# A change to a kernel

A Trainium2 kernel in raw Bass. Each change is traced through the code before it is run; then its result is given, and at the end why.

## The inputs

From the reference program:

~~~python
kernel_name = 'mk_metaformer_d4_conv_nchw128_r4_93643e'
~~~

The reference program's inputs, by name, type and shape:

~~~text
x: float32 [8, 32, 16, 16]
L0_conv_Wq: float32 [32, 32]
L0_conv_bq: float32 [32]
L0_conv_Wk: float32 [32, 32]
L0_conv_bk: float32 [32]
L0_conv_Wv: float32 [32, 32]
L0_conv_bv: float32 [32]
L0_ffn_router_w: float32 [32, 8]
L0_ffn_router_b: float32 [8]
L0_ffn_expert_w: float32 [8, 32, 32]
L0_ffn_expert_b: float32 [8, 32]
L1_conv_W: float32 [32, 32, 3, 3]
L1_ffn_gate_w: float32 [16, 32]
L1_ffn_gate_b: float32 [16]
L1_ffn_weight1: float32 [16, 33, 128]
L1_ffn_weight2: float32 [16, 129, 32]
L2_conv_Wv: float32 [32, 32]
L2_conv_bv: float32 [32]
L2_conv_Wom: float32 [32, 108]
L2_conv_bom: float32 [108]
L2_conv_Wo: float32 [32, 32]
L2_conv_gamma: float32 [32]
L2_conv_beta: float32 [32]
L2_conv_Wc: float32 [32, 32]
L2_ffn_router_w: float32 [32, 8]
L2_ffn_router_b: float32 [8]
L2_ffn_expert_w: float32 [8, 32, 32]
L2_ffn_expert_b: float32 [8, 32]
L3_conv_Wk: float32 [32, 32]
L3_conv_bk: float32 [32]
L3_conv_Wq: float32 [32, 32]
L3_conv_bq: float32 [32]
L3_conv_Wv: float32 [32, 32]
L3_conv_bv: float32 [32]
L3_conv_Wu: float32 [32, 32]
L3_conv_bu: float32 [32]
L3_conv_pos_enc: float32 [4, 3969]
L3_ffn_gate_w: float32 [16, 32]
L3_ffn_gate_b: float32 [16]
L3_ffn_weight1: float32 [16, 33, 128]
L3_ffn_weight2: float32 [16, 129, 32]
~~~

## The kernel

This version passes the check below. Parts that the changes do not touch are left out, as marked.

~~~python
import concourse.bass as bass
from concourse import mybir
from contextlib import ExitStack
B, C, HH, WW = 8, 32, 16, 16
NPIX = HH * WW
P = 128
B4 = P // C
NBH = B // B4
NT = B * NPIX // P
F = NT * C
E8 = 8
E16, HID = 16, 128
HEADS, HC = 4, 8
G, CG, K9 = 4, 8, 9
NA, NR = 2, 9
GP = G // 2
PADW = HH + 2
KG = K9 * G
COLS = 2 * CG * NR
HYN = KG * NR
# ... lines 21 to 23 left out
VALS = 2 * B4 * CG
PIECES = ((0, 0), (0, 1), (1, 0), (1, 1), (0, 2), (1, 2))
HXN = K9 * NPIX
LXW = 96
BIG = 1e30
NEG = -3e38
TURNED = 8
# ... lines 31 to 37 stand in the diff
GROUPS3 = 8
ON_ACT = 2
SHARED = 7
D_TAPS, A_TAPS = (0, 2, 4, 6, 8), (1, 3, 5)
TAPS = (0, 1, 2, SHARED, 4, 3, 6, 5, 8)
# ... lines 43 to 47 left out
def columns(spec):
    at, out = 0, {}
    for name, n in spec:
        out[name] = at
        at += n
# ... lines 53 to 59 stand in the diff
WA_SPEC = [("q0", 128), ("k0", 128), ("v0", 128), ("bq0", 1), ("bk0", 1), ("bv0", 32)]
WA, NWA = columns(WA_SPEC)
WB_SPEC = [("r0", 32), ("rb0", E8), ("ew0", B4 * 256), ("eb0", 512),
# ... lines 63 to 69 stand in the diff
WD_SPEC = [("q1", 128), ("k1", 128), ("v1", 128), ("bq1", 1), ("bk1", 1), ("bv1", 32), ("u1", 128),
           ("bu1", 32), ("rel", 2 * HEADS * NPIX),
           ("gw1", 256), ("gb1", 1), ("w11", E16 * HID), ("w21", E16 * C), ("b21", E16)]
WD, NWD = columns(WD_SPEC)
def metaformer(nc, x_in, cst_in, wa_in, wb_in, wc_in, wd_in, out):
    fp32 = mybir.dt.float32
    ALU, ACT, AX = mybir.AluOpType, mybir.ActivationFunctionType, mybir.AxisListType
    with ExitStack() as ctx:
        widths = {}
        def sb(name, cols, parts=P):
            t = ctx.enter_context(nc.sbuf_tensor(name, [parts, cols], fp32))
# ... lines 81 to 90 left out
        sem = lambda name: ctx.enter_context(nc.semaphore(name))
        XT, XN, XNC, YC = sb("XT", F), sb("XN", F), sb("XNC", F), sb("YC", F)
        SQ = sb("SQ", F)
        XC = sb("XC", F)
        cst, wa, wb, wc, wd = sb("cst", NCST), sb("wa", NWA), sb("wb", NWB), sb("wc", NWC), sb("wd", NWD)
        s16, mean, var, sd, rstd = (sb(n, NT) for n in ("s16", "mean", "var", "sd", "rstd"))
        QC, VT = sb("QC", HEADS * F), sb("VT", F)
        SM = sb("SM", 3 * 512)
        mx, nm, rs, den, e0 = (sb(n, 64) for n in ("mx", "nm", "rs", "den", "e0"))
        bqh = sb("bqh", HEADS)
# ... lines 101 to 110 left out
        ACC, D2 = sb("ACC", F), sb("D2", F)
# ... lines 112 to 118 left out
        c1, c2 = sb("c1", 4), sb("c2", 4)
        base = sb("base", 2 * 3 * KG)
        OM = sb("OM", 3 * B * 2 * KG)
        LX, LY, MM = ((OM, t * B * 2 * KG) for t in range(3))
# ... lines 123 to 128 left out
        SMT = sb("SMT", F)
# ... lines 130 to 132 left out
        psum = ctx.enter_context(nc.psum_tensor("bank", [P, 8 * 512], fp32))
# ... lines 134 to 140 left out
        bank = [Bank(i) for i in range(8)]
# ... lines 142 to 145 left out
        def cv(name, n, c=0, p0=0, np_=P):
            return cst[p0:p0 + np_, CST[name] + c:CST[name] + c + n]
        ident = cv("ident", 128)
        head_s = sem("head_loaded")
        x_in_s, cst_s, wa_s, wb_s, wc_s, wd_s, out_s = (
# ... lines 151 to 156 stand in the diff
            sem(n) for n in ("q_done", "k_done", "v_done", "qc_ready", "keys_ready", "vt_ready", "bqh_ready"))
        act_keys_ready = sem("act_keys_ready")
        scored, nm_ready, p_ready, pt_done, pts_ready, av_done = (
            sem(n) for n in ("scored", "nm_ready", "p_ready", "pt_done", "pts_ready", "av_done"))
        yg_ready, yg_turned = sem("yg_ready"), sem("yg_turned")
        kc_ready, vm_ready, scored3, nm3_ready, p3_ready, pt3_done, pts3_dve, pts3_act = (
            sem(n) for n in ("kc_ready", "vm_ready", "scored3", "nm3_ready", "p3_ready", "pt3_done", "pts3_dve", "pts3_act"))
        av3_done, yv_ready, yv_turned = (sem(n) for n in ("av3_done", "yv_ready", "yv_turned"))
        pad_asked, pad_ready = sem("pad_asked"), sem("pad_ready")
        att_ready, att_turned, attc_ready, u_done = (
            sem(n) for n in ("att_ready", "att_turned", "attc_ready", "u_done"))
        routed, gate_ready, ex_ready, expert_done, expert_used = (
            sem(n) for n in ("routed", "gate_ready", "ex_ready", "expert_done", "expert_used"))
        halved = sem("halved")
        pa_set, h_turned, ht_ready = sem("pa_set"), sem("h_turned"), sem("ht_ready")
        gw_ready, gw_turned, gwt_ready, bias_done, bias_ready, xt_biased = (
            sem(n) for n in ("gw_ready", "gw_turned", "gwt_ready", "bias_done", "bias_ready", "xt_biased"))
        xp_ready, dsum_ready, box_ready, pool_chain, l2_done, d2_ready, l2_ready, lo_ready, lo_turned = (
            sem(n) for n in ("xp_ready", "dsum_ready", "box_ready", "pool_chain", "l2_done", "d2_ready", "l2_ready",
                             "lo_ready", "lo_turned"))
        d_ready, d_used, a_ready, a_used = (
            sem(n) for n in ("d_ready", "d_used", "a_ready", "a_used"))
        ec_logits, ec_max, ec_exp, g_ready, g_turned, gt_ready, pooled, pa_ready = (
            sem(n) for n in ("ec_logits", "ec_max", "ec_exp", "g_ready", "g_turned", "gt_ready", "pooled", "pa_ready"))
        h_done, h_ready, o_done, oc_ready, oc_turned, ob_ready, ec_out = (
            sem(n) for n in ("h_done", "h_ready", "o_done", "oc_ready", "oc_turned", "ob_ready", "ec_out"))
        om_done, om_used, val_done, val_used, lxa_ready, xw_ready, lxa_clear = (
            sem(n) for n in ("om_done", "om_used", "val_done", "val_used", "lxa_ready", "xw_ready", "lxa_clear"))
        def pointed(turn, b):
            return 3 * turn + (1 if b == 0 else 2 if b < B4 else 3)
# ... lines 187 to 193 stand in the diff
        bnv_ready, bsd_ready, yc_ready, wc_done = (sem(n) for n in ("bnv_ready", "bsd_ready", "yc_ready", "wc_done"))
        fin_turned, fin_ready = sem("fin_turned"), sem("fin_ready")
        block = ctx.enter_context(nc.Block())
        def after(eng, s, value):
            if not isinstance(value, int) or value > 0:
                eng.wait_ge(s, value)
        @block.sync
        def _(sp):
# ... lines 202 to 207 left out
            sp.dma_start(wc[:, :], wc_in).then_inc(wc_s, 16)
# ... lines 209 to 215 left out
        def _(pool):
# ... lines 217 to 227 left out
            by_trio = lambda t, col: view(t, col, [[NR, 3], [3 * NR, 3 * G], [1, NR]])
# ... lines 229 to 243 left out
            def pairs(turn, b, half):
# ... lines 245 to 247 left out
                pool.tensor_tensor(second, second, first, ALU.add).then_inc(paired, 1)
            def last(turn, b, half):
                i = B * turn + b
                pool.wait_ge(prod_used, IMQ * i + 5 + half)
                pool.wait_ge(paired, 4 * i + 1 + half)
                second, third = (view(prd(i, half), t * TRIO, [[1, TRIO // GP]]) for t in (1, 2))
                pool.tensor_tensor(second, second, third, ALU.add).then_inc(paired, 1)
            def top2(turn):
                for s in range(NT // 2):
# ... lines 257 to 259 left out
                    if s == 4:
                        pool.wait_ge(bias_ready, turn + 1)
                        pool.tensor_tensor(XT[:, :], XT[:, :], SQ[:, :], ALU.add).then_inc(xt_biased, 1)
            pool.wait_ge(pa_set, 2)
            top2(0)
            links = [0]
            def add(out, a, b, op=ALU.add):
                links[0] += 1
                pool.tensor_tensor(out, a, b, op).then_inc(pool_chain, 1)
                pool.wait_ge(pool_chain, links[0])
# ... lines 270 to 279 left out
            add(inner(SQP), inner(XP), inner(XP), ALU.mult)
# ... lines 281 to 285 left out
            box = view(YC, 0, [[NPIX, NBH], [WW, HH], [1, WW]])
# ... lines 287 to 301 left out
            pool.memset(view(VM, 0, [[1, HEADS * F]]), 0.0).then_inc(km_clear, 1)
# ... lines 303 to 306 left out
        def _(act):
            tables = [0]
            def table(func):
                act.activation(spare[:, tables[0]:tables[0] + 1], cv("one", 1), func)
                tables[0] += 1
# ... lines 312 to 317 stand in the diff
                if padded:
                    act.wait_ge(pool_set, 2)
                for bh in range(NBH):
                    act.wait_ge(xn_turned, NBH * n + bh + 1)
                    src = bank[NORM_BANKS[n] if bh else 0]
                    if padded:
                        ins = act.activation(view(XP, bh * PADW * PADW + PADW + 1, [[PADW, HH], [1, WW]]),
                                             view(src, 0, [[WW, HH], [1, WW]]), ACT.Copy)
                    else:
                        ins = act.activation(XNC[:, bh * NPIX:(bh + 1) * NPIX], src[:, 0:NPIX], ACT.Copy)
                ins.then_inc(xp_ready if padded else xnc_ready, 1)
                if then is not None:
                    table(then)
            def keys(w, bias, clear):
                act.wait_ge(km_clear, clear)
                act.wait_ge(k_done, clear)
                for bh in range(NBH):
                    for b4 in range(B4 - ACT_KEYS[clear - 1], B4):
                        act.activation(view(KM, (bh * B4 + b4) * NPIX, [[1, NPIX]], C * b4, C),
                                       view(bank[0], bh * NPIX, [[1, NPIX]], C * b4, C), ACT.Identity,
                                       bias=view(w, bias, [[1, 1]], C * b4, C)).then_inc(act_keys_ready, 1)
            def attend(first, steps):
                for s in range(first, first + steps + 4):
                    if s < first + steps:
                        act.wait_ge(nm_ready, s + 1)
                        for j in range(2):
                            u = 2 * (s - first) + j
                            at = (s % 3) * 512 + j * 256
                            ins = act.activation(SM[:, at:at + 256], SM[:, at:at + 256], ACT.Exp, scale=-1.0,
                                                 bias=nm[:, u:u + 1], accum_out=rs[:, u:u + 1])
                        ins.then_inc(p_ready, 1)
                    if s - 4 >= first and s % 4 == 3:
                        gr = s // 4 - 1
                        act.wait_ge(av_done, gr + 1)
                        act.activation(view(YG, (gr - first // 4) * NPIX, [[1, NPIX]]), bank[1 + 2 * (gr % 2)][:, 0:NPIX],
                                       ACT.Copy).then_inc(yg_ready, 1)
            def top2(turn):
# ... lines 355 to 357 left out
                act.activation(GT[:, 0:P], bank[6][:, 0:P], ACT.Copy).then_inc(gwt_ready, 1)
                act.wait_ge(bias_done, turn + 1)
                act.activation(SQ[:, :], bank[7][:, :], ACT.Copy).then_inc(bias_ready, 1)
            def expert_choice(turn):
                act.wait_ge(ec_max, turn + 1)
                act.activation(PB[:, :], MK[:, :], ACT.Exp, bias=nm[:, 0:1], accum_out=rs[:, 0:1]).then_inc(ec_exp, 1)
                table(ACT.Gelu)
                act.wait_ge(g_turned, turn + 1)
                act.activation(GT[:, :], bank[2][:, 0:NPIX], ACT.Copy).then_inc(gt_ready, 1)
                act.wait_ge(pooled, turn + 1)
                act.wait_ge(pa_set, 2 * turn + 1)
                act.activation(view(PA, 0, [[1, B], [C, E16]], n=C), view(bank[3], 0, [[E16, B], [1, E16]], n=C),
                               ACT.Copy).then_inc(pa_ready, 1)
# ... lines 371 to 373 left out
                act.activation(view(HT, 0, [[1, F]]), bank[6][:, :], ACT.Copy).then_inc(ht_ready, 1)
# ... lines 375 to 380 left out
            act.activation(QC[:, 0:F], bank[1][:, :], ACT.Identity, bias=wa[:, WA["bq0"]:WA["bq0"] + 1]).then_inc(qc_ready, 1)
# ... lines 382 to 390 left out
            def distances(i):
                k = 0
                for n, (tap, j) in enumerate(UNITS):
# ... lines 394 to 398 left out
                    act.activation(view(RINGS, slot, [[NPIX, NBH], [WW, HH], [1, WW]]),
                                   view(XP, tap // 3 * PADW + tap % 3, [[PADW * PADW, NBH], [PADW, HH], [1, WW]]),
                                   ACT.Abs, scale=-1.0, bias=view(wb, w_at, [[1, 1]])).then_inc(a_ready, 1)
# ... lines 402 to 407 left out
            act.activation(D2[:, :], D2[:, :], ACT.Sqrt).then_inc(l2_ready, 1)
# ... lines 409 to 411 left out
            def points_out(i):
                act.wait_ge(t_done, i + 1)
                after(act, sel_done, 9 * (i - 1))
                act.activation(view(LXT, i % 2 * NPIX, [[1, NPIX]], n=LXW), bank[7][0:LXW, 0:NPIX],
                               ACT.Copy).then_inc(lxt_ready, 1)
            def rows_hat(i):
# ... lines 418 to 421 left out
                act.activation(hy, hy, ACT.Relu, scale=-1.0, bias=cv("one", 1)).then_inc(hy_ready, 1)
            def hats(i, t):
                if i > 1:
                    act.wait_ge(prod_done, IMQ * (i - 2) + 2 * t + 2)
                hx = i % 2 * HXN + 3 * t * NPIX
                act.wait_ge(sel_done, 9 * i + 3 * t + 3)
                act.activation(view(HX, hx, [[NPIX, 3], [1, NPIX]]), view(bank[4], 0, [[512, 3], [1, NPIX]]), ACT.Abs,
                               bias=cv("mx", 1)).then_inc(abs_done, 1)
# ... lines 430 to 439 stand in the diff
                    i = B * turn + b
                    if b == 0:
                        points_out(i)
                        rows_hat(i)
                    hats(i, 0)
                    if b > 1:
                        rows_hat(i)
                    hats(i, 1)
                    if b + 1 < B:
                        points_out(i + 1)
# ... lines 450 to 469 stand in the diff
            act.wait_ge(q_done, 2)
            act.wait_ge(bqh_ready, 1)
            def heads(h):
                act.activation(QC[:, h * F:(h + 1) * F], bank[7][:, :], ACT.Identity, scale=cv("hm", 1, h),
                               bias=bqh[:, h:h + 1]).then_inc(qc_ready, 1)
            def probabilities(s):
                act.wait_ge(nm3_ready, s + 1)
                for j in range(2):
                    u, at = 2 * s + j, s % 6 * 512 + j * 256
                    ins = act.activation(view(SM3, at, [[1, 256]]), view(SM3, at, [[1, 256]]), ACT.Exp, scale=-1.0,
                                         bias=nm[:, u:u + 1], accum_out=rs[:, u:u + 1])
# ... lines 481 to 483 left out
            for gr in range(GROUPS3):
                for i in range(4):
# ... lines 486 to 488 left out
                    if gr == 5 and i == 0:
                        act.wait_ge(av3_done, 4)
                        act.activation(view(YV, 0, [[1, NPIX]]), values3_bank[:, 0:NPIX], ACT.Copy).then_inc(yv_ready, 1)
# ... lines 492 to 494 left out
                act.activation(view(PTS, s % TURNED * 512, [[1, 512]]), turned3_bank[s % 3][:, :], ACT.Copy).then_inc(pts3_act, 1)
            act.wait_ge(av3_done, 8)
            act.activation(view(YV, NPIX, [[1, NPIX]]), values3_bank[:, NPIX:F], ACT.Copy).then_inc(yv_ready, 1)
            act.wait_ge(att_turned, 1)
            act.activation(YC[:, :], bank[1][:, :], ACT.Copy).then_inc(attc_ready, 1)
# ... lines 500 to 502 left out
        def _(dve):
            links = [0]
            def link(ins):
                links[0] += 1
                ins.then_inc(dve_chain, 1)
                dve.wait_ge(dve_chain, links[0])
            def tiles(t, col=0):
                return view(t, col, [[C, NT], [1, C]])
            def per_tile(t):
                return view(t, 0, [[1, NT], [0, C]])
            def norm(n):
                half = NT // 2
# ... lines 515 to 537 stand in the diff
                    dve.tensor_tensor(of(XN, bh), of(XN, bh), per_tile(rstd, bh), ALU.mult).then_inc(xn_ready, 1)
                dve.wait_ge(xn_ready, NBH * (n + 1))
            def keys(w, bias, clear):
                dve.wait_ge(km_clear, clear)
                for b in range(B):
# ... lines 543 to 545 left out
                    dve.tensor_scalar(view(KM, b * NPIX, [[1, NPIX]], C * b4, C),
                                      view(bank[0], bh * NPIX, [[1, NPIX]], C * b4, C),
                                      view(w, bias, [[1, 1]], C * b4, C), None, ALU.add).then_inc(keys_ready, 1)
            def attend(first, steps, l3):
                for s in range(first, first + steps + 2):
                    if s < first + steps:
# ... lines 552 to 554 left out
                        for j in range(2):
                            u = 2 * r + j
                            at = (s % 3) * 512 + j * 256
                            if l3:
                                add = view(wd, WD["rel"] + (j * HEADS + r % HEADS) * NPIX, [[1, NPIX]])
                            else:
                                add = cv("mask", NPIX, j * NPIX)
                            start = -NEG if l3 else cv("floor", 1, j)
# ... lines 563 to 570 left out
            def top2(turn, rb, w):
                by_e = lambda t: view(t, 0, [[E8, NT], [1, E8]])
                one = lambda t: view(t, 0, [[1, NT], [0, E8]])
# ... lines 574 to 578 left out
                dve.tensor_tensor(by_e(LG), by_e(LG), one(s16), ALU.subtract).then_inc(gate_ready, 1)
# ... lines 580 to 594 left out
                dve.tensor_tensor(by_e(GW), by_e(GW), one(mean), ALU.mult).then_inc(gw_ready, 1)
                dve.wait_ge(gw_ready, turn + 1)
                def weighted(s):
                    dve.wait_ge(expert_done, turn * 8 + s + 1)
                    dve.tensor_tensor(view(PR, (s % 3) * 512, [[256, 2], [E8, C], [1, E8]]),
                                      view(bank[2 + s % 4], 0, [[256, 2], [E8, C], [1, E8]]),
                                      view(GW, (s // 4 * 8 + s % 4) * E8, [[4 * E8, 2], [0, C], [1, E8]]), ALU.mult).then_inc(expert_used, 1)
# ... lines 602 to 611 left out
            def expert_choice(turn, w, at):
# ... lines 613 to 615 left out
                dve.tensor_scalar(nm[:, 0:1], mx[:, 0:1], -1.0, None, ALU.mult).then_inc(ec_max, 1)
# ... lines 617 to 621 left out
                dve.scalar_tensor_tensor(GX[:, :], MK[:, :], 0.0, PB[:, :], ALU.is_lt, ALU.mult).then_inc(g_ready, 1)
# ... lines 623 to 627 left out
                dve.tensor_tensor(view(OB, 0, [[C, B], [1, C]]), view(bank[6], 0, [[0, B], [1, C]]),
                                  view(cst, CST["ecmask"], [[1, B], [0, C]]), ALU.mult).then_inc(ob_ready, 1)
# ... lines 630 to 650 left out
            link(dve.tensor_tensor(by_unit(e0), by_unit(e0), view(cst, CST["npad"], [[0, 2], [1, 2], [0, 4]]), ALU.mult))
# ... lines 652 to 683 left out
            dve.tensor_scalar(D2[:, :], D2[:, :], 1e-12, None, ALU.max).then_inc(d2_ready, 1)
# ... lines 685 to 688 left out
            dve.scalar_tensor_tensor(ACC[:, :], ACC[:, :], -1.0, D2[:, :], ALU.mult, ALU.subtract).then_inc(lo_ready, 1)
# ... lines 690 to 698 left out
            link(dve.tensor_tensor(view(base, 0, [[3 * KG, 2], [1, 3 * KG]]), view(cst, CST["geo"], [[3 * KG, 2], [1, 3 * KG]]),
                                   view(wc, WC["bom"], [[0, 2], [1, 3 * KG]]), ALU.add))
            def offsets(turn, n):
                half = n % 2
                bk, col, b, count = ((bank[4 + half], 0, 0, 1), (bank[half], 3 * KG, 1, B4 - 1), (bank[half], 0, B4, B4))[n // 2]
                dve.wait_ge(om_done, 6 * turn + n + 1)
                dve.tensor_tensor(view(OM, (2 * b + half) * KG, [[2 * B * KG, 3], [2 * KG, count], [1, KG]]),
                                  view(bk, col, [[KG, 3], [3 * KG, count], [1, KG]]),
                                  view(base, half * 3 * KG, [[KG, 3], [0, count], [1, KG]]), ALU.add).then_inc(om_used, 1)
                dve.wait_ge(om_used, 6 * turn + n + 1)
            def points(b, count):
# ... lines 710 to 717 left out
                dve.scalar_tensor_tensor(lxa[1], twelves(AM), BIG, twelves(LX), ALU.mult, ALU.add).then_inc(lxa_ready, 1)
            def values(turn, bh):
                dve.wait_ge(val_done, NBH * turn + bh + 1)
                dve.tensor_tensor(view(VB, bh * B4 * COLS, [[NR, VALS], [1, NR]]), view(bank[2], 0, [[1, VALS], [VALS, NR]]),
                                  view(wc, WC["bval"], [[1, VALS], [0, NR]]), ALU.add).then_inc(val_used, 1)
            def sample(i, t, half):
# ... lines 724 to 727 left out
                dve.tensor_tensor(view(prd(i, half), t * TRIO, [[3 * COLS, GP], [6 * NR, CG], [1, 6 * NR]]),
                                  view(bank[q % 2 * 2], 0, [[512, GP], [6 * NR, CG], [1, 6 * NR]]),
                                  view(HY, (i % 2 * 2 + half) * HYN + t * 3 * G * NR, [[6 * NR, GP], [0, CG], [1, 6 * NR]]),
                                  ALU.mult).then_inc(prod_used, 1)
            def sums(i, half, part):
                bh, b4 = divmod(i % B, B4)
                at = bh * NPIX + half * P + b4 * C
                if part == 2:
                    dve.wait_ge(paired, 4 * i + 3 + half)
                    ins = dve.tensor_reduce(view(SMT, at, [[1, C // 2]]),
                                            view(prd(i, half), TRIO, [[3 * NR, C // 2], [1, 3 * NR]]), AX.X, ALU.add)
                    if half:
                        ins.then_inc(smp_ready, 1)
                    return
                c = C // 2 + part * (C // 4)
                dve.wait_ge(prod_used, IMQ * i + 5 + half)
                dve.wait_ge(paired, 4 * i + 1 + half)
                dve.tensor_reduce(view(SMT, at + c, [[1, C // 4]]),
                                  view(prd(i, half), TRIO + c * 3 * NR, [[3 * NR, C // 4], [TRIO, 2], [1, 3 * NR]]), AX.XY,
                                  ALU.add)
            def deform(turn):
                offsets(turn, 0)
                offsets(turn, 1)
                if turn == 0:
                    dve.wait_ge(lxa_clear, 1)
                points(0, 1)
                offsets(turn, 2)
                offsets(turn, 3)
                values(turn, 0)
                points(1, B4 - 1)
                offsets(turn, 4)
                offsets(turn, 5)
                for b in range(B):
                    i = B * turn + b
                    for u in range(IMQ):
                        sample(i, *divmod(u, 2))
                        if b:
                            sums(i - 1, *PIECES[u])
                        if b == 0 and u == 1:
                            points(B4, B4)
                        if b == 1 and u == 0:
                            values(turn, 1)
# ... lines 770 to 793 stand in the diff
            dve.wait_ge(wd_s, 16)
            dve.tensor_scalar(bqh[:, :], cv("hm", HEADS), wd[:, WD["bq1"]:WD["bq1"] + 1], None, ALU.mult)\
               .then_inc(bqh_ready, 1)
            dve.wait_ge(k_done, 2)
            dve.tensor_scalar(view(KC, 0, [[1, F]]), bank[6][:, :], wd[:, WD["bk1"]:WD["bk1"] + 1], None, ALU.add).then_inc(kc_ready, 1)
            dve.wait_ge(v_done, 2)
            dve.wait_ge(km_clear, 2)
            by_head = lambda t, o, step: view(t, o, [[HC, HEADS], [step, NT], [1, HC]])
            dve.tensor_tensor(view(VM, 0, [[F + HC, HEADS], [C, NT], [1, HC]]), by_head(bank[5], 0, C),
                              by_head(wd, WD["bv1"], 0), ALU.add).then_inc(vm_ready, 1)
            def extremes(s):
                h, i = s // 4 % HEADS, s % 4
                dve.wait_ge(scored3, s + 1)
                after(dve, pt3_done, s - 5)
                for j in range(2):
                    u, at = 2 * s + j, s % 6 * 512 + j * 256
                    ins = dve.tensor_tensor_reduce(view(SM3, at, [[1, 256]]), scores3_bank[i][:, j * 256:j * 256 + 256],
                                                   view(wd, WD["rel"] + (j * HEADS + h) * NPIX, [[1, NPIX]]),
# ... lines 812 to 844 left out
        def _(pe):
            def turn4(dst, src, s):
                for g in range(4):
                    ins = pe.transpose(dst[:, g * P:(g + 1) * P], src[:, g * P:(g + 1) * P], ident)
                ins.then_inc(s, 1)
            def keep_warm(bk, count):
                for _ in range(count):
                    pe.matmul(bk[:, 0:P], ident, ident, start=True, stop=True)
# ... lines 853 to 861 left out
            def w_(t, at, n=P, p0=0, np_=P):
                return t[p0:p0 + np_, at:at + n]
            def project(turn, t, at, banks, spare_bank):
                pe.wait_ge(xnc_ready, {0: 1, 1: 6}[turn])
                pe.matmul(banks[0][:, :], w_(t, at["k"]), XNC[:, :], start=True, stop=True).then_inc(k_done, 1)
                pe.matmul(banks[1][:, :], w_(t, at["q"]), XNC[:, :], start=True, stop=True).then_inc(q_done, 1)
# ... lines 868 to 921 left out
            def top2(turn, w, at, nx):
                pe.wait_ge(xnc_ready, nx)
# ... lines 924 to 927 left out
                for s in range(NT // 2):
# ... lines 929 to 936 left out
                    if s == 3:
                        keep_warm(bank[7], FILL_GATES)
                        pe.wait_ge(gw_ready, turn + 1)
                        pe.transpose(bank[6][:, 0:P], GW[:, :], ident).then_inc(gw_turned, 1)
# ... lines 941 to 943 left out
            def expert_choice(turn, w, at, nx):
                pe.wait_ge(xnc_ready, nx)
# ... lines 946 to 964 left out
                for e in range(E16):
                    q, j = divmod(e, 4)
                    ins = pe.matmul(bank[4][C * j:C * (j + 1), q * HID:(q + 1) * HID], view(PA, e * C, [[1, C]], n=C + 1),
                                    w[0:C + 1, at["w1"] + e * HID:at["w1"] + (e + 1) * HID], start=True, stop=True,
                                    skip_group_check=True)
# ... lines 970 to 980 left out
                pe.transpose(bank[6][:, 0:C], OC[:, :], cst[0:C, CST["ident"]:CST["ident"] + C]).then_inc(oc_turned, 1)
# ... lines 982 to 1006 left out
            def sums(i):
                kd = ka = 0
                for n, (tap, j) in enumerate(UNITS):
# ... lines 1010 to 1017 left out
                    pe.matmul(bank[2][32 * j:32 * j + 32, :], cv(rep, 32, 28 - 4 * i), RINGS[:, slot:slot + F],
                              start=(i == 0 and tap == TAPS[0]), stop=(i == 7 and tap == TAPS[-1]),
                              skip_group_check=True).then_inc(used, 1)
            def dot(tap):
                pe.matmul(bank[5][:, :], w_(wb, WB["w9"] + tap * P), tap_of(XP, tap), start=(tap == 0), stop=False)
            for i, dots in enumerate(((0,), (1, 2), (3,), (4,), (5, 6), (7,), (8,), ())):
# ... lines 1024 to 1026 left out
                if i == 6:
                    pe.wait_ge(box_ready, 1)
                    pe.matmul(bank[5][:, :], cv("nhalf", P), YC[:, :], start=False, stop=True).then_inc(l2_done, 1)
                    pe.wait_ge(dsum_ready, 1)
                    pe.matmul(bank[2][:, :], cv("nrep", P), SQ[:, :], start=False, stop=False, skip_group_check=True)
                    pe.matmul(bank[2][0:64, :], cv("nrep", 64), tap_of(XP, SHARED), start=False, stop=False,
                              skip_group_check=True)
# ... lines 1034 to 1039 left out
            def turn_points(turn, b):
# ... lines 1041 to 1043 left out
                for half in range(2):
                    ins = pe.transpose(bank[7][0:LXW, half * P:(half + 1) * P], view(LXA, (b * 2 + half) * LXW, [[1, LXW]]), ident)
                ins.then_inc(t_done, 1)
            def spread(turn, k):
# ... lines 1048 to 1050 left out
                for quad in range(3):
                    pe.matmul(bank[4 + quad][:, 0:NPIX], cv("select", P, t * P, 32 * quad, 32),
                              view(LXT, i % 2 * NPIX, [[1, NPIX]], 32 * quad, 32), start=True, stop=True).then_inc(sel_done, 1)
            def products(turn, n):
# ... lines 1055 to 1064 left out
                for k3 in range(3):
                    for gp in range(GP):
                        ins = pe.matmul(view(bank[q % 2 * 2 + gp], k3 * NR, [[3 * NR, 2 * CG], [1, NR]]),
                                        view(HX, b % 2 * HXN + (3 * t + k3) * NPIX + half * P, [[1, P]], 64 * gp, 64),
                                        view(VB, b * COLS, [[NR, 2 * CG], [1, NR]], 64 * gp, 64),
                                        start=True, stop=True, skip_group_check=True)
# ... lines 1071 to 1076 stand in the diff
                              w_(wc, WC["om"] + at, count * 3 * KG), start=True, stop=True).then_inc(om_done, 1)
                def values(bh, first, end):
                    pe.wait_ge(xw_ready, NBH * turn + bh + 1)
                    for r in range(first, end):
                        for g in range(G):
                            ins = pe.matmul(view(bank[2], VALS * r, [[1, VALS]], 32 * g, 32),
                                            view(XW, (bh * NR + r) * NA * WW, [[1, NA * WW]]),
                                            w_(wc, WC["val"] + VALS * g, VALS), start=True, stop=True, skip_group_check=True)
                    if end == NR:
# ... lines 1086 to 1092 left out
                values(0, 4, NR)
# ... lines 1094 to 1102 left out
                for n in range(IMQ * B):
                    products(turn, n)
                    if n in spread_at:
                        spread(turn, spread_at[n])
                    if n in points_at:
                        turn_points(turn, points_at[n])
# ... lines 1109 to 1135 stand in the diff
            pe.wait_ge(wd_s, 16)
            project(1, wd, {"q": WD["q1"], "k": WD["k1"], "v": WD["v1"]}, (bank[6], bank[7], bank[5]), bank[4])
            def scores3(gr):
                bh, h = divmod(gr, HEADS)
                if bh == 0:
# ... lines 1141 to 1152 left out
            def turn3(s):
# ... lines 1154 to 1163 left out
                for j in range(2):
                    for kt in range(2):
                        ins = pe.transpose(turned3_bank[s % 3][:, (2 * kt + j) * P:(2 * kt + j + 1) * P],
                                           view(SM3, s % 6 * 512 + (2 * j + kt) * P, [[1, P]]), ident)
                ins.then_inc(pt3_done, 1)
            def values3(gr):
# ... lines 1170 to 1172 left out
                if gr == 0:
                    pe.wait_ge(qc_ready, 1 + HEADS)
# ... lines 1175 to 1202 left out
            for g in range(4):
                ins = pe.matmul(bank[2][:, g * P:(g + 1) * P], YC[:, g * P:(g + 1) * P], w_(wd, WD["u1"]),
# ... lines 1205 to 1209 left out
            for bh in range(NBH):
                for half in range(2):
                    g = 2 * bh + half
                    ins = pe.transpose(bank[bh][:, half * P:(half + 1) * P], XT[:, g * P:(g + 1) * P], ident)
                ins.then_inc(fin_turned, 1)
def _constants(np):
    c = np.zeros((P, NCST), np.float32)
    def put(name, a):
        c[:, CST[name]:CST[name] + a.shape[1]] = a
    p = np.arange(P)
    pix = np.arange(NPIX)
    put("ident", np.eye(P))
    ky, kx = pix // WW, pix % WW
    for half in range(2):
        qy, qx = half * 8 + p // WW, p % WW
        near = (abs(qy[:, None] - ky) <= 3) & (abs(qx[:, None] - kx) <= 3)
        c[:, CST["mask"] + half * NPIX:CST["mask"] + (half + 1) * NPIX] = np.where(near, 0.0, -BIG)
        npad = 49 - near.sum(1)
        c[:, CST["floor"] + half] = np.where(npad > 0, 0.0, -NEG)
        c[:, CST["npad"] + half] = npad
        geo = np.zeros((P, 3, K9, G))
        k = np.arange(K9)
        geo[:, 0] = (qx[:, None] + k % 3 - 1)[:, :, None]
        geo[:, 1] = (qy[:, None] + k // 3 - 1)[:, :, None]
        c[:, CST["geo"] + half * 3 * KG:CST["geo"] + (half + 1) * 3 * KG] = geo.reshape(P, -1)
    put("one", np.ones((P, 1)))
    put("eps6", np.full((P, 1), 1e-6))
# ... lines 1237 to 1242 stand in the diff
    rep = p[:, None] // C == np.arange(60) - 28
    put("rep1", rep)
    put("rep2", 2.0 * rep)
    put("nrep", -1.0 * (p[:, None] // C == p[None] % B4))
    put("nhalf", -0.5 * (p[:, None] // C == p[None] % B4))
    put("avg", (p[:, None] % C == p[None] % C) / (B * NPIX))
    put("ecmask", p[:, None] // E16 == np.arange(B))
    put("keys", np.tile(E8 - np.arange(E8), (P, 1)))
    dt = np.array([[ON_DVE[UNITS.index((t, j))] for t in range(9)] for j in range(4)])
    put("dtaps", dt[p // 32])
    return c
def _layouts(np, a):
    f = np.float32
    def blocks(w):
        r = np.zeros((P, B4 * w.shape[1]), f)
        for b in range(B4):
            r[b * C:(b + 1) * C, b * w.shape[1]:(b + 1) * w.shape[1]] = w
        return r
    def rows(v):
        return np.tile(v.reshape(1, -1), (P, 1))
    def pack(spec, n, parts):
        out = np.zeros((P, n), f)
        for name, width in spec.items():
            v = parts[name]
            out[0:v.shape[0], width:width + v.shape[1]] = v
        return out
    def top2(i):
        l = f"L{i}_ffn_"
        ew = a[l + "expert_w"].transpose(1, 2, 0).reshape(C, C * E8)
        eb = np.zeros((NT, E8, NT, C), f)
        for t in range(NT):
            eb[t, :, t] = a[l + "expert_b"]
        return blocks(a[l + "router_w"]), rows(a[l + "router_b"]), blocks(ew), eb.reshape(P, NT * C)
    def ec(i):
        l = f"L{i}_ffn_"
        gw = np.zeros((P, NBH, B, E16), f)
        for b in range(B):
            gw[b % B4 * C:(b % B4 + 1) * C, b // B4, b] = a[l + "gate_w"].T
        gb = np.tile(a[l + "gate_b"], B).reshape(P, 1)
# ... lines 1282 to 1285 left out
    col4 = lambda v: np.tile(v, B4).reshape(P, 1)
    wa = pack(WA, NWA, {"q0": blocks(a["L0_conv_Wq"].T), "k0": blocks(a["L0_conv_Wk"].T),
                        "v0": blocks(a["L0_conv_Wv"].T), "bq0": col4(a["L0_conv_bq"]), "bk0": col4(a["L0_conv_bk"]),
# ... lines 1289 to 1291 left out
    wf = np.repeat(w.transpose(0, 2, 1).reshape(C, 288), B4, axis=0)
    w9 = np.zeros((B4, C, 9, C, B4), f)
# ... lines 1294 to 1297 left out
    wb = pack(WB, NWB, {"r0": r0, "rb0": rb0, "ew0": ew0, "eb0": eb0, "lw": np.tile(lw, (B4, 1)), "wf": wf,
                        "w9": w9.reshape(P, 9 * P), "gw0": gw, "gb0": gb, "w10": w1, "w20": w2, "b20": b2})
    kinds = np.array([[g * 3 * K9 + (2 * k + t if t < 2 else 2 * K9 + k) for k in range(K9) for g in range(G)]
                      for t in range(3)]).reshape(-1)
    val, bval = np.zeros((B4, C, G, B4, CG, 2), f), np.zeros((G, 32, B4, CG, 2), f)
    for g in range(G):
        bval[g, :, :, :, g % 2] = a["L2_conv_bv"].reshape(G, CG)[g]
        for b in range(B4):
            val[b, :, g, b, :, g % 2] = a["L2_conv_Wv"].reshape(C, G, CG)[:, g]
    wo = a["L2_conv_Wo"].reshape(GP, 2, CG, C).transpose(0, 2, 1, 3).reshape(C, C)
# ... lines 1308 to 1314 stand in the diff
    span = 2 * WW - 1
    rel = np.zeros((P, 2, HEADS, NPIX), f)
    for half in range(2):
        q = half * P + p
        at = (pix[None] // WW - q[:, None] // WW + HH - 1) * span + pix[None] % WW - q[:, None] % WW + WW - 1
        rel[:, half] = a["L3_conv_pos_enc"][:, at].transpose(1, 0, 2)
    gw, gb, w1, w2, b2 = ec(3)
    wd = pack(WD, NWD, {"q1": blocks(a["L3_conv_Wq"].T), "k1": blocks(a["L3_conv_Wk"].T),
                        "v1": blocks(a["L3_conv_Wv"].T), "bq1": col4(a["L3_conv_bq"]), "bk1": col4(a["L3_conv_bk"]),
                        "bv1": rows(a["L3_conv_bv"]), "u1": blocks(a["L3_conv_Wu"].T), "bu1": rows(a["L3_conv_bu"]),
                        "rel": rel.reshape(P, -1), "gw1": gw, "gb1": gb, "w11": w1, "w21": w2, "b21": b2})
    return wa, wb, wc, wd
def kernel(**inputs):
# ... lines 1328 to 1333 left out
    arrays.update(zip(("wa", "wb", "wc", "wd"), _layouts(_np, a)))
# ... lines 1335 to 1340 left out
~~~

## The check

Each version is built for the chip and then run in the instruction-level simulator with its race detector on. The run must end, and the outputs must be finite and agree with the reference within bounds. A version can fail by a data race, a semaphore race, a deadlock, NaN or inf, wrong values, a read of memory that it has not written, or a refusal by the build. The simulator fills memory that was never written with NaN and refuses most reads of bytes that still belong to an earlier tile.

## Change 1, to the kernel above

~~~diff
--- before.py
+++ after.py
@@ -31,7 +31,7 @@
 ACT_KEYS = (2, 1)
 NORM_BANKS = (7, 3, 1, 5, 5, 5, 1, 5)
 FILL_BN = 6
-FILL_TAIL = 22
+FILL_TAIL = 16
 FILL_KEYS = (3, 3)
 FILL_GATES = 11
 FILL, FILL_EC = (18, 23, 40, 20, 12, 22, 40, 22), 16
@@ -53,7 +53,7 @@
     return out, at
 HEAD = 128 + 4
 CST_SPEC = [("ident", 128), ("one", 1), ("eps6", 1), ("eps5", 1), ("zero", 1),
-            ("mask", 512), ("floor", 2), ("npad", 2), ("hm", HEADS), ("geo", 2 * 3 * KG), ("select", 3 * P), ("mx", 1), ("yg", NR),
+            ("mask", 512), ("floor", 2), ("npad", 2), ("hm", HEADS), ("geo", 2 * 3 * KG), ("select", 3 * P), ("mx", 1), ("part", 1), ("yg", NR),
             ("rep1", 60), ("rep2", 60), ("nrep", 128), ("nhalf", 128), ("avg", 128),
             ("ecmask", B), ("keys", E8), ("dtaps", 9)]
 CST, NCST = columns(CST_SPEC)
@@ -63,7 +63,7 @@
            ("lw", 288), ("wf", 288), ("w9", 9 * 128),
            ("gw0", 256), ("gb0", 1), ("w10", E16 * HID), ("w20", E16 * C), ("b20", E16)]
 WB, NWB = columns(WB_SPEC)
-WC_SPEC = [("om", B4 * 3 * KG), ("bom", 3 * KG), ("val", G * VALS), ("bval", VALS), ("wo", 128),
+WC_SPEC = [("om", B4 * 3 * KG), ("bom", 3 * KG), ("val", G * VALS), ("bval", VALS), ("wo", 128), ("wo4", 128),
            ("gamma", 1), ("beta", 1), ("wc", 128),
            ("r1", 32), ("rb1", E8), ("ew1", B4 * 256), ("eb1", 512)]
 WC, NWC = columns(WC_SPEC)
@@ -151,6 +151,7 @@
             sem(n) for n in ("x_loaded", "cst_loaded", "wa_loaded", "wb_loaded", "wc_loaded", "wd_loaded", "stored"))
         dve_chain, pool_set, km_clear = sem("dve_chain"), sem("pool_set"), sem("km_clear")
         x_turned, x_ready = sem("x_turned"), sem("x_ready")
+        centred, sq_made = sem("centred"), sem("sq_made")
         var_ready, sd_ready, xn_ready, xn_turned, xnc_ready = (
             sem(n) for n in ("var_ready", "sd_ready", "xn_ready", "xn_turned", "xnc_ready"))
         q_done, k_done, v_done, qc_ready, keys_ready, vt_ready, bqh_ready = (
@@ -187,7 +188,7 @@
         t_done, lxt_ready, sel_done, abs_done, hat_ready, dy_ready, hy_abs, hy_ready, hym_ready, prod_done, prod_used = (
             sem(n) for n in ("t_done", "lxt_ready", "sel_done", "abs_done", "hat_ready", "dy_ready", "hy_abs", "hy_ready",
                              "hym_ready", "prod_done", "prod_used"))
-        paired = sem("paired")
+        paired, wo_done = sem("paired"), sem("wo_done")
         smp_ready, smp_turned, sc_ready, mean_done, mean_ready, sum_ready, sum_done, cen_ready, sq_ready, sq_done, bn_ready, dc_ready = (
             sem(n) for n in ("smp_ready", "smp_turned", "sc_ready", "mean_done", "mean_ready", "sum_ready", "sum_done", "cen_ready",
                              "sq_ready", "sq_done", "bn_ready", "dc_ready"))
@@ -312,6 +313,10 @@
             def norm(n, eps, padded=False, then=None):
                 table(ACT.Sqrt)
                 for bh in range(NBH):
+                    act.wait_ge(centred, NBH * n + bh + 1)
+                    act.activation(SQ[:, bh * NPIX:(bh + 1) * NPIX], XN[:, bh * NPIX:(bh + 1) * NPIX],
+                                   ACT.Square).then_inc(sq_made, 1)
+                for bh in range(NBH):
                     act.wait_ge(var_ready, NBH * n + bh + 1)
                     act.activation(sd[:, 8 * bh:8 * bh + 8], var[:, 8 * bh:8 * bh + 8], ACT.Sqrt, scale=1.0 / C,
                                    bias=cv(eps, 1)).then_inc(sd_ready, 1)
@@ -430,10 +435,10 @@
                 act.wait_ge(abs_done, 3 * i + t + 1)
                 act.activation(view(HX, hx, [[1, 3 * NPIX]]), view(HX, hx, [[1, 3 * NPIX]]), ACT.Relu, scale=-1.0,
                                bias=cv("one", 1)).then_inc(hat_ready, 1)
-            def deform(turn, src, src_ready, count):
-                act.wait_ge(src_ready, count)
+            def deform(turn, src, src_ready, counts):
                 after(act, val_done, NBH * turn)
                 for bh in range(NBH):
+                    act.wait_ge(src_ready, counts[bh])
                     act.activation(view(XW, bh * NR * NA * WW, [[NA * WW, NR], [WW, NA], [1, WW]]),
                                    view(src, bh * NPIX, [[WW, NR], [7 * WW, NA], [1, WW]]), ACT.Copy).then_inc(xw_ready, 1)
                 for b in range(B):
@@ -450,20 +455,27 @@
                     hats(i, 2)
                     if b == 0:
                         rows_hat(i + 1)
-                act.wait_ge(smp_turned, turn + 1)
-                act.activation(YC[:, :], bank[0][:, :], ACT.Copy, accum_out=c2[:, 3:4]).then_inc(sc_ready, 1)
+                for bh in range(NBH):
+                    act.wait_ge(smp_turned, NBH * turn + bh + 1)
+                    act.activation(YC[:, bh * NPIX:(bh + 1) * NPIX], bank[7 - bh][:, 0:NPIX], ACT.Copy).then_inc(sc_ready, 1)
                 act.wait_ge(mean_ready, turn + 1)
-                act.activation(D2[:, :], bank[1][:, :], ACT.Square, bias=c1[:, 0:1], accum_out=c2[:, 0:1]).then_inc(sq_ready, 1)
+                for bh in range(NBH):
+                    act.wait_ge(wo_done, NBH * turn + bh + 1)
+                    if bh:
+                        act.wait_ge(cen_ready, NBH * turn + 1)
+                    act.activation(D2[:, bh * NPIX:(bh + 1) * NPIX], bank[4 - 4 * bh][:, 0:NPIX], ACT.Square, bias=c1[:, 0:1],
+                                   accum_out=c2[:, 3 * bh:3 * bh + 1]).then_inc(sq_ready, 1)
                 table(ACT.Sqrt)
                 act.wait_ge(bnv_ready, turn + 1)
                 act.activation(c2[:, 1:2], c2[:, 2:3], ACT.Sqrt).then_inc(bsd_ready, 1)
                 act.wait_ge(bn_ready, turn + 1)
                 if turn == 0:
-                    act.activation(YC[:, :], ACC[:, :], ACT.Relu, scale=c1[:, 2:3],
-                                   bias=wc[:, WC["beta"]:WC["beta"] + 1]).then_inc(dc_ready, 1)
+                    for bh in range(NBH):
+                        act.activation(YC[:, bh * NPIX:(bh + 1) * NPIX], ACC[:, bh * NPIX:(bh + 1) * NPIX], ACT.Relu,
+                                       scale=c1[:, 2:3], bias=wc[:, WC["beta"]:WC["beta"] + 1]).then_inc(dc_ready, 1)
             act.wait_ge(wc_s, 16)
-            deform(0, XNC, xnc_ready, 4)
-            deform(1, YC, dc_ready, 1)
+            deform(0, XNC, xnc_ready, (4, 4))
+            deform(1, YC, dc_ready, (1, 2))
             norm(5, "eps5", then=ACT.Exp)
             top2(1)
             norm(6, "eps6", then=ACT.Exp)
@@ -515,23 +527,17 @@
                 of = lambda t, bh: view(t, bh * NPIX, [[C, half], [1, C]])
                 per_tile = lambda t, bh: view(t, bh * half, [[1, half], [0, C]])
                 one = lambda t, bh: t[:, bh * half:(bh + 1) * half]
-                steps = (lambda bh: dve.tensor_reduce(one(s16, bh), of(XT, bh), AX.X, ALU.add),
-                         lambda bh: dve.tensor_scalar(one(mean, bh), one(s16, bh), 1.0 / C, None, ALU.mult),
-                         lambda bh: dve.tensor_tensor(of(XN, bh), of(XT, bh), per_tile(mean, bh), ALU.subtract),
-                         lambda bh: dve.tensor_tensor(of(SQ, bh), of(XN, bh), of(XN, bh), ALU.mult),
-                         lambda bh: dve.tensor_reduce(one(var, bh), of(SQ, bh), AX.X, ALU.add))
-                for k, step in enumerate(steps):
-                    for bh in range(NBH):
-                        if k:
-                            dve.wait_ge(dve_chain, links[0] - 1)
-                        ins = step(bh)
-                        if k < len(steps) - 1:
-                            links[0] += 1
-                            ins.then_inc(dve_chain, 1)
-                        else:
-                            ins.then_inc(var_ready, 1)
-                            if bh == 0:
-                                dve.wait_ge(dve_chain, links[0])
+                for bh in range(NBH):
+                    ins = dve.tensor_reduce(one(s16, bh), of(XT, bh), AX.X, ALU.add)
+                    links[0] += 1
+                    ins.then_inc(dve_chain, 1)
+                for bh in range(NBH):
+                    dve.wait_ge(dve_chain, links[0] - 1 + bh)
+                    dve.scalar_tensor_tensor(of(XN, bh), per_tile(s16, bh), -1.0 / C, of(XT, bh), ALU.mult,
+                                             ALU.add).then_inc(centred, 1)
+                for bh in range(NBH):
+                    dve.wait_ge(sq_made, NBH * n + bh + 1)
+                    dve.tensor_reduce(one(var, bh), of(SQ, bh), AX.X, ALU.add).then_inc(var_ready, 1)
                 for bh in range(NBH):
                     dve.wait_ge(sd_ready, NBH * n + bh + 1)
                     link(dve.reciprocal(one(rstd, bh), one(sd, bh)))
@@ -770,24 +776,33 @@
                 for piece in PIECES:
                     sums(B * turn + B - 1, *piece)
                 dve.wait_ge(sum_done, turn + 1)
-                dve.tensor_copy(c1[:, 1:2], bank[2][:, 0:1]).then_inc(sum_ready, 1)
+                dve.tensor_copy(c1[:, 1:2], bank[5][:, 0:1]).then_inc(sum_ready, 1)
                 dve.wait_ge(mean_done, turn + 1)
                 dve.tensor_scalar(c1[:, 0:1], bank[3][:, 0:1], -1.0, None, ALU.mult).then_inc(mean_ready, 1)
-                dve.wait_ge(sq_ready, turn + 1)
-                dve.tensor_scalar(ACC[:, :], bank[1][:, :], c1[:, 0:1], None, ALU.add).then_inc(cen_ready, 1)
-                dve.wait_ge(cen_ready, turn + 1)
+                for bh in (1, 0):
+                    dve.wait_ge(wo_done, NBH * turn + bh + 1)
+                    if bh == 0:
+                        dve.wait_ge(sq_ready, NBH * turn + 1)
+                    dve.tensor_scalar(ACC[:, bh * NPIX:(bh + 1) * NPIX], bank[4 - 4 * bh][:, 0:NPIX], c1[:, 0:1], None,
+                                      ALU.add).then_inc(cen_ready, 1)
+                dve.wait_ge(cen_ready, NBH * (turn + 1))
                 dve.wait_ge(sq_done, turn + 1)
-                dve.tensor_scalar(c2[:, 2:3], bank[4][:, 0:1], 1e-5, None, ALU.add).then_inc(bnv_ready, 1)
+                dve.tensor_scalar(c2[:, 2:3], bank[2][:, 0:1], 1e-5, None, ALU.add).then_inc(bnv_ready, 1)
                 dve.wait_ge(bsd_ready, turn + 1)
                 link(dve.reciprocal(c1[:, 3:4], c2[:, 1:2]))
                 dve.tensor_tensor(c1[:, 2:3], c1[:, 3:4], wc[:, WC["gamma"]:WC["gamma"] + 1], ALU.mult).then_inc(bn_ready, 1)
                 dve.wait_ge(bn_ready, turn + 1)
             deform(0)
             deform(1)
-            link(dve.tensor_scalar(ACC[:, :], ACC[:, :], c1[:, 2:3], wc[:, WC["beta"]:WC["beta"] + 1], ALU.mult, ALU.add))
-            dve.tensor_tensor(YC[:, :], ACC[:, :], XNC[:, :], ALU.add).then_inc(yc_ready, 1)
-            dve.wait_ge(wc_done, 1)
-            link(dve.tensor_tensor(XT[:, :], XT[:, :], bank[4][:, :], ALU.add))
+            for bh in range(NBH):
+                half = lambda t: t[:, bh * NPIX:(bh + 1) * NPIX]
+                link(dve.tensor_scalar(half(ACC), half(ACC), c1[:, 2:3], wc[:, WC["beta"]:WC["beta"] + 1], ALU.mult, ALU.add))
+                dve.tensor_tensor(half(YC), half(ACC), half(XNC), ALU.add).then_inc(yc_ready, 1)
+            for bh in range(NBH):
+                half = lambda t: t[:, bh * NPIX:(bh + 1) * NPIX]
+                dve.wait_ge(wc_done, bh + 1)
+                ins = dve.tensor_tensor(half(XT), half(XT), bank[(4, 6)[bh]][:, 0:NPIX], ALU.add)
+            link(ins)
             norm(5)
             top2(1, WC["rb1"], wc)
             norm(6)
@@ -1071,6 +1086,8 @@
                 ins.then_inc(prod_done, 1)
             def deform(turn, src):
                 def offsets(bk, b, count, half):
+                    if turn and b == B4:
+                        pe.wait_ge(dc_ready, 2)
                     g = 2 * (b // B4) + half
                     at = b % B4 * 3 * KG
                     pe.matmul(bk[:, at:at + count * 3 * KG], src[:, g * P:(g + 1) * P],
@@ -1109,27 +1126,47 @@
                     if n == IMQ:
                         pe.wait_ge(prod_used, IMQ * B * turn + IMQ)
                         values(1, 0, NR)
-                keep_warm(bank[7], FILL_TAIL)
+                def parts(bh):
+                    for g in (2 * bh, 2 * bh + 1):
+                        ins = pe.matmul(bank[5][:, 0:1], SMT[:, g * P:(g + 1) * P], cv("part", 1), start=(g == 0),
+                                        stop=(g == 3), skip_group_check=True)
+                    if bh:
+                        ins.then_inc(sum_done, 1)
+                    for half in range(2):
+                        g = 2 * bh + half
+                        ins = pe.transpose(bank[7 - bh][:, half * P:(half + 1) * P], SMT[:, g * P:(g + 1) * P], ident)
+                    ins.then_inc(smp_turned, 1)
+                def mixed(bh):
+                    pe.wait_ge(sc_ready, NBH * turn + bh + 1)
+                    pe.matmul(bank[4 - 4 * bh][:, 0:NPIX], w_(wc, WC["wo"]), YC[:, bh * NPIX:(bh + 1) * NPIX], start=True,
+                              stop=True).then_inc(wo_done, 1)
+                pe.wait_ge(smp_ready, B * turn + B4)
+                parts(0)
+                mixed(0)
+                keep_warm(bank[6], FILL_TAIL)
                 pe.wait_ge(smp_ready, B * (turn + 1))
-                turn4(bank[0], SMT, smp_turned)
-                pe.wait_ge(sc_ready, turn + 1)
-                pe.matmul(bank[2][:, 0:1], cv("avg", P), c2[:, 3:4], start=True, stop=True).then_inc(sum_done, 1)
-                pe.matmul(bank[1][:, :], w_(wc, WC["wo"]), YC[:, :], start=True, stop=True)
+                parts(1)
                 pe.wait_ge(sum_ready, turn + 1)
-                pe.matmul(bank[3][:, 0:1], w_(wc, WC["wo"]), c1[:, 1:2], start=True, stop=True).then_inc(mean_done, 1)
+                pe.matmul(bank[3][:, 0:1], w_(wc, WC["wo4"]), c1[:, 1:2], start=True, stop=True).then_inc(mean_done, 1)
+                mixed(1)
                 keep_warm(bank[5], FILL_BN)
-                pe.wait_ge(sq_ready, turn + 1)
-                pe.matmul(bank[4][:, 0:1], cv("avg", P), c2[:, 0:1], start=True, stop=True).then_inc(sq_done, 1)
+                for bh in range(NBH):
+                    pe.wait_ge(sq_ready, NBH * turn + bh + 1)
+                    ins = pe.matmul(bank[2][:, 0:1], cv("avg", P), c2[:, 3 * bh:3 * bh + 1], start=(bh == 0), stop=bool(bh),
+                                    skip_group_check=True)
+                ins.then_inc(sq_done, 1)
                 keep_warm(bank[5], FILL_BN)
             pe.wait_ge(xnc_ready, 4)
             deform(0, XNC)
             pe.wait_ge(dc_ready, 1)
             deform(1, YC)
-            pe.wait_ge(yc_ready, 1)
-            for g in range(4):
-                ins = pe.matmul(bank[4][:, g * P:(g + 1) * P], YC[:, g * P:(g + 1) * P], w_(wc, WC["wc"]),
-                                start=True, stop=True)
-            ins.then_inc(wc_done, 1)
+            for bh in range(NBH):
+                pe.wait_ge(yc_ready, bh + 1)
+                for half in range(2):
+                    g = 2 * bh + half
+                    ins = pe.matmul(bank[(4, 6)[bh]][:, half * P:(half + 1) * P], YC[:, g * P:(g + 1) * P], w_(wc, WC["wc"]),
+                                    start=True, stop=True)
+                ins.then_inc(wc_done, 1)
             norm(5)
             top2(1, wc, {"r": WC["r1"], "eb": WC["eb1"], "ew": WC["ew1"]}, 5)
             norm(6)
@@ -1237,6 +1274,7 @@
     put("eps5", np.full((P, 1), 1e-5))
     put("hm", (p[:, None] % C // HC == np.arange(HEADS)) * np.float32(HC ** -0.5))
     put("mx", -(p[:, None] % WW))
+    put("part", np.full((P, 1), 1.0 / (B * NPIX)))
     row, col = p[:, None] % 32, np.arange(3 * P)[None]
     put("select", (row // 8 == col // P) & (row % 8 == col % P // WW) & (p[:, None] < LXW))
     put("yg", np.tile(np.arange(NR), (P, 1)))
@@ -1308,7 +1346,7 @@
     r1, rb1, ew1, eb1 = top2(2)
     wc = pack(WC, NWC, {"om": blocks(a["L2_conv_Wom"][:, kinds]), "bom": rows(a["L2_conv_bom"][kinds]),
                         "val": val.reshape(P, G * VALS), "bval": bval.reshape(P, VALS),
-                        "wo": blocks(wo), "gamma": col4(a["L2_conv_gamma"]),
+                        "wo": blocks(wo), "wo4": np.tile(wo, (B4, B4)), "gamma": col4(a["L2_conv_gamma"]),
                         "beta": col4(a["L2_conv_beta"]), "wc": blocks(a["L2_conv_Wc"].T),
                         "r1": r1, "rb1": rb1, "ew1": ew1, "eb1": eb1})
     p, pix = np.arange(P), np.arange(NPIX)
~~~

### Trace

1. Hunks in order.
 - FILL_TAIL goes from 22 to 16.
 - CST gains `part` (1 column) and WC gains `wo4` (128 columns).
 - New semaphores: `centred`, `sq_made`, `wo_done`.
 - ACT `norm` gains two Square halves, XN to SQ.
 - ACT `deform` takes per-half `counts` and halves the YC copy (banks 7, 6), the D2 Square (banks 4, 0; c2 columns 0, 3) and the Relu.
 - DVE `norm` becomes reduce, centre, wait on `sq_made`, reduce.
 - The DVE tail of `deform` reads bank 5 for the sum, bank 3 for the mean, banks 0 and 4 for ACC, and bank 2 for the variance. YC and XT are done in halves.
 - PE gets `parts` and `mixed`, a `dc_ready` wait in `offsets`, and wc products in banks 4 and 6.
 - The constants `part` and `wo4` are filled.

2. Space and fill. The growth is 129 fp32 columns, 516 bytes per partition, plus three semaphores, so no sum is needed. `put("part", ...)` and `"wo4": np.tile(wo, (B4, B4))` write the new columns at [128,1] and [128,128]. They travel in the existing cst and wc loads.

3. Norm, first trip (n=0). DVE issues two reduces into s16, and links reaches L. It waits for L-1 before half 0 and for L before half 1, which are its own in-order increments. The centring computes `s16 * (-1/C) + XT`, which is XT minus the mean. ACT waits `centred` 1, then 2, and squares; DVE waits `sq_made` 1, then 2, and reduces SQ into var.
 - Is the in-place `XN * rstd` safe after the DVE write of XN? DVE passed `sq_made`, which follows ACT's wait on `centred`, so both the write and ACT's read are complete.
 - For the last norm (n=7) the counts are 15 and 16 on both sides.
 - SQ is rewritten by ACT at n+1 only after its own `var_ready` waits of norm n. The top2 users of SQ feed XT, and the DVE wait on `xt_biased` is among the omitted lines.

4. PE tail, turn 0. `smp_ready` rises once per image, on piece (1,2). Value 4 means images 0 to 3, which is SMT columns 0 to 255. `parts(0)` reads exactly columns 0 to 255 while DVE still writes 256 to 511.
 - Which banks are free then? Products use banks 0 to 3, which DVE may still be reading. `parts(0)` writes 5 and 7, `mixed(0)` writes 4, keep_warm writes 6.
 - Banks 4 to 6 were last read by ACT's Abs, ahead of the `hat_ready` that feeds the last products (the product waits are left out). Bank 7 was read by `points_out`, whose `lxt_ready` precedes spread by name, though that wait is also left out. No conflict shows in the printed lines.

5. Accumulation in bank 5. It starts at g=0 and stops at g=3. Between the two `parts` calls PE writes banks 7, 4 and 6 only, so the bits of bank 5 survive. The sum over four tiles of 128 pixels, each scaled by 1/2048, gives a per-(b4,c) partial. `wo4` then sums over b4 and mixes channels, which is the batch mean of the mixed output. The arithmetic agrees with the old `avg` followed by `wo`. keep_warm on bank 5 comes after PE's `sum_ready` wait, so the DVE read of column 0 is over.

6. Does a cycle of waits exist?
 - ACT: `smp_turned` 1 and 2, then `mean_ready`.
 - PE: `sum_ready` (DVE, after `sum_done`), the mean product, then `sc_ready` 2 and `wo_done` 2.
 - ACT Square half 0 needs `wo_done` 1. DVE half 1 needs `wo_done` 2. ACT half 1 needs `cen_ready` 1. DVE half 0 needs `sq_ready` 1.
 Each is satisfied by something earlier. In turn 1 the values are 3 and 4 in the same order. ACT on bank 4 beside DVE on bank 0, and then the reverse, never share a bank.

7. The DVE operands in that tail:
 `dve.tensor_scalar(c1[:, 0:1], bank[3][:, 0:1], -1.0, ...).then_inc(mean_ready, 1)`
 `dve.wait_ge(wo_done, NBH * turn + bh + 1)` with bh=1 first
 `dve.tensor_scalar(ACC[...], bank[4 - 4 * bh]..., c1[:, 0:1], ...)`
 The second DVE instruction takes as its per-partition scalar the column that the preceding DVE instruction wrote. What orders that read after the write? The old code waited `sq_ready`, which ACT raises only after its own `mean_ready` wait, so the write was covered transitively. That wait now stands under `if bh == 0`, and the loop runs `(1, 0)`, so half 1 goes without it.

8. Can `wo_done` 2 carry the order instead? It comes from `mixed(1)` on PE. PE's waits before it are `smp_ready` 8, `sum_ready` 1 and `sc_ready` 2. `sum_ready` is raised by the earlier DVE copy to c1 column 1. `sc_ready` 2 is raised by ACT before it reaches `act.wait_ge(mean_ready, turn + 1)`. PE never waits `mean_ready`. So `wo_done` 2 can rise with the c1 write unfinished: PE raises `mean_done`, then goes straight on to `mixed(1)`. No `wait_ge(mean_ready, ...)` on DVE is printed.

9. Does queue order on DVE suffice? The Trainium skill's VectorE page states that the DRAIN does not make a same-engine read-after-write safe. A [P,1] value used as the next instruction's per-partition scalar was read stale in every trial without a semaphore. The surrounding kernel respects this: `link` waits after each such write, and DVE waits its own `bn_ready`, `om_used` and `cen_ready`. The read of `c1[:, 0:1]` for half 1 is therefore unordered with its write, in turn 0 and again in turn 1.

10. Remaining places.
 - Variance: bank 2 accumulates c2 columns 0 and 3, each after its own `sq_ready`, start then stop, with nothing of PE's in bank 2 between them.
 - Relu halves: `dc_ready` 1 admits offsets of half 0, and `if turn and b == B4` waits 2 for half 1; ACT copies to XW with counts (1, 2).
 - Final halves: each YC write follows a link on ACC; the wc products in banks 4 and 6 wait `yc_ready` 1 and 2; DVE reads them after `wc_done` 1 and 2. The closing `link(ins)` covers both XT halves by in-order increments.

11. Weighing. Build, space, banks and counts show no earlier fault. The one open access is DVE's half-1 centring, which reads `c1[:, 0:1]` with no wait that follows its write. It stands on every schedule as a missing order, so a race detector should report it in turn 0, before any value comparison. A stale value there would be a secondary effect. The forecast is a data race on c1. The remaining doubt is whether the detector orders back-to-back instructions of one engine.

Verdict before the run: it fails with a data race (chance of passing: 9 in 100).

### Result

The version failed with a data race.

~~~text
RaceCondition: Single-core race (core 0)
READ(c1) without proper synchronization with prior op WRITE(c1) which is DVE instruction #457, but this READ is only synchronized with DVE instructions through #456.
Prior Instruction I-2206 : DVE TensorScalarPtr wait:S[mean_done]>=1 out=[dt.float32@c1_set:[[4, 128], [1, 1]]] in=[dt.float32@bank_set+1536:[[4096, 128], [1, 1]], -1] op0=AluOpType.mult reverse0=False op1=AluOpType.bypass reverse1=False apply_transpose=False is_tensor_scalar_addr=False is_scalar_tensor_tensor=False is_tensor_tensor_scan=False negate_second_output=False  update:S[mean_ready]++1
Current Instruction I-2208 : DVE TensorScalarPtr wait:S[wo_done]>=2 out=[dt.float32@ACC_set+256:[[512, 128], [1, 256]]] in=[dt.float32@bank_set:[[4096, 128], [1, 256]], dt.float32@c1_set:[[4, 128], [1, 1]]] op0=AluOpType.add reverse0=False op1=AluOpType.bypass reverse1=False apply_transpose=False is_tensor_scalar_addr=False is_scalar_tensor_tensor=False is_tensor_tensor_scan=False negate_second_output=False  update:S[cen_ready]++1
~~~

## Trying a fix

Steps 7 to 9 found it. I-2206 is the `mean_ready` write of c1 (#457); I-2208 is the half-1 centring, waiting only `wo_done` 2, so DVE is ordered through #456. A `mean_ready` wait ahead of the loop orders both halves, in both turns.

~~~diff
--- before.py
+++ after.py
@@ -780,4 +780,5 @@
                 dve.wait_ge(mean_done, turn + 1)
                 dve.tensor_scalar(c1[:, 0:1], bank[3][:, 0:1], -1.0, None, ALU.mult).then_inc(mean_ready, 1)
+                dve.wait_ge(mean_ready, turn + 1)
                 for bh in (1, 0):
                     dve.wait_ge(wo_done, NBH * turn + bh + 1)
~~~

DVE raises `mean_ready` once per turn, so `turn + 1` is met by its own preceding write and brings no cycle and no new count. Both ACC halves then read a finished c1. ACT and PE keep their waits, and the printed banks, YC halves and c2 columns show no second conflict. What remains is a fault in left-out lines that the first race hid, such as an earlier user of SQ or of banks 4 to 7. Chance of passing: 86 in 100.

The patched version passed the check.

The pass confirms that waiting for the write's own `mean_ready` increment closes the race in both turns, and that no fault the simulator finds lay behind it; the patched version was not run on a chip. The patch cures the fault, and the halves and bank split stay. DVE gives up only issuing the half-1 centring before the c1 write completes. A `mean_ready` wait on PE before `mixed(1)` would also order it, but would make PE wait for that write too.

## Why change 1 failed

The deciding rule comes from the Trainium skill's VectorE page, as step 9 uses it: program order on DVE does not make such a read safe. Before the change, `dve.wait_ge(sq_ready, turn + 1)` stood ahead of the whole centring. The page's stale reads had no wait in between; here the `wo_done` wait may give the write time to land, so a stale read on a chip is possible but not shown.

The trace in hindsight. The forecast of a data race on c1 was right, and steps 7 to 9 decided it.

The recounts hold: turn 1 uses `sc_ready` and `wo_done` 3 and 4, the last norm reaches 15 and 16, growth is 129 columns or 516 bytes, and 4 tiles of 128 pixels scaled by 1/2048 agree with `part`.

Step 4 rested partly on left-out product and spread waits, and step 3 on an omitted `xt_biased` wait. Step 10 is wrong on one ground: the half-0 XT add carries no increment. Only the half-1 add does, through `link(ins)`, and it covers half 0 because DVE's instructions complete in order. The message settles step 11's doubt about back-to-back instructions of one engine. The patched version's pass shows no other fault that the simulator finds.

To carry over. When a change splits, reorders or makes conditional a wait, check that each instruction behind it still has, somewhere before it, a wait that follows the write of every operand it reads, [P,1] scalar or tensor, or, if the same engine wrote it, a wait or an explicit drain that follows the write.
